# A change to a kernel

A Trainium2 kernel in Tile. Each change is traced through the code before it is run; then its result is given, and at the end why.

## The reference

~~~python
import numpy as np
import jax
import jax.numpy as jnp
def _softmax(x, axis=-1):
    return jax.nn.softmax(x, axis=axis)
def _gelu(x):
    return jax.nn.gelu(x, approximate=True)
def _silu(x):
    return jax.nn.silu(x)
def _sigmoid(x):
    return jax.nn.sigmoid(x)
def _layernorm(x, axis=-1, eps=1e-05):
    m = jnp.mean(x, axis=axis, keepdims=True)
    v = jnp.var(x, axis=axis, keepdims=True)
    return (x - m) / jnp.sqrt(v + eps)
def _scatter_add(tgt, idx, src, axis=0):
    return tgt.at[idx].add(src)
def _segment_sum(src, seg, n):
    return jax.ops.segment_sum(src, seg, n)
kernel_name = 'mk_prb_d1_jaxref_r2_d10c29'
def setup_inputs(seed: int=0):
    np.random.seed(seed)
    _w = jnp.asarray
    def _L0_attn_setup():
        import jax, jax.numpy as jnp
        import numpy as np
        B, S, D, H = (4, 1024, 512, 16)
        HD = D // H
        key = jax.random.key(seed)
        ks = jax.random.split(key, 5)
        s = 1.0 / np.sqrt(D)
        return {'x': jax.random.normal(ks[0], (B, S, D), dtype=jnp.float32), 'W_attn': jax.random.normal(ks[1], (D, 3 * D), dtype=jnp.float32) * s, 'b_attn': jnp.zeros((3 * D,), dtype=jnp.float32), 'W_proj': jax.random.normal(ks[2], (D, D), dtype=jnp.float32) * s, 'b_proj': jnp.zeros((D,), dtype=jnp.float32)}
    _L0_attn_in = _L0_attn_setup()
    def _L0_ffn_setup():
        import jax, jax.numpy as jnp
        import numpy as np
        BLOCK = 16
        _GRID = jnp.array([0.0, 0.5, 1.0, 1.5, 2.0, 3.0, 4.0, 6.0], dtype=jnp.float32)
        _MID = jnp.array([0.25, 0.75, 1.25, 1.75, 2.5, 3.5, 5.0], dtype=jnp.float32)
        def fp4_quant_dequant(x):
            shape = x.shape
            xb = x.reshape(shape[:-1] + (shape[-1] // BLOCK, BLOCK))
            scale = jnp.max(jnp.abs(xb), axis=-1, keepdims=True) / 6.0
            scale = jnp.maximum(scale, jnp.float32(1e-12))
            xn = xb / scale
            idx = jnp.searchsorted(_MID, jnp.abs(xn))
            q = _GRID[idx] * jnp.sign(xn) * scale
            return q.reshape(shape)
        def fp4_linear(x, w):
            xq = fp4_quant_dequant(x)
            wq = fp4_quant_dequant(w)
            return jnp.einsum('bsk,nk->bsn', xq, wq)
        key = jax.random.key(seed)
        k1, k2, k3, k4 = jax.random.split(key, 4)
        H, I = (512, 1408)
        x = jax.random.normal(k1, (4, 2048, H), dtype=jnp.float32)
        w_gate = jax.random.normal(k2, (I, H), dtype=jnp.float32) * 0.02
        w_up = jax.random.normal(k3, (I, H), dtype=jnp.float32) * 0.02
        w_down = jax.random.normal(k4, (H, I), dtype=jnp.float32) * 0.02
        return {'x': x, 'w_gate': w_gate, 'w_up': w_up, 'w_down': w_down}
    _L0_ffn_in = _L0_ffn_setup()
    _d = {'L0_attn_x': _L0_attn_in['x'], 'L0_attn_W_attn': _L0_attn_in['W_attn'], 'L0_attn_b_attn': _L0_attn_in['b_attn'], 'L0_attn_W_proj': _L0_attn_in['W_proj'], 'L0_attn_b_proj': _L0_attn_in['b_proj'], 'L0_ffn_w_gate': _L0_ffn_in['w_gate'], 'L0_ffn_w_up': _L0_ffn_in['w_up'], 'L0_ffn_w_down': _L0_ffn_in['w_down']}
    _x0 = _d['L0_attn_x']
    _d['L0_attn_x'] = jax.random.normal(jax.random.fold_in(jax.random.key(seed), 1), (8, 1024, 512), dtype=_x0.dtype)
    del _x0
    return _d
def reference(L0_attn_x, L0_attn_W_attn, L0_attn_b_attn, L0_attn_W_proj, L0_attn_b_proj, L0_ffn_w_gate, L0_ffn_w_up, L0_ffn_w_down):
    def _L0_attn_ref(x, W_attn, b_attn, W_proj, b_proj):
        import jax, jax.numpy as jnp
        import numpy as np
        B, S, D, H = (4, 1024, 512, 16)
        HD = D // H
        Bx, Sx, Dx = x.shape
        qkv = x @ W_attn + b_attn
        q, k, v = jnp.split(qkv, 3, axis=-1)
        q = q.reshape(Bx, Sx, H, HD).transpose(0, 2, 1, 3)
        k = k.reshape(Bx, Sx, H, HD).transpose(0, 2, 1, 3)
        v = v.reshape(Bx, Sx, H, HD).transpose(0, 2, 1, 3)
        att = jnp.einsum('bhqd,bhkd->bhqk', q, k) * HD ** (-0.5)
        causal = jnp.tril(jnp.ones((Sx, Sx), dtype=bool))
        att = jnp.where(causal[None, None], att, -jnp.inf)
        att = jax.nn.softmax(att, axis=-1)
        y = jnp.einsum('bhqk,bhkd->bhqd', att, v)
        y = y.transpose(0, 2, 1, 3).reshape(Bx, Sx, Dx)
        return y @ W_proj + b_proj
    def _L0_ffn_ref(x, w_gate, w_up, w_down):
        import jax, jax.numpy as jnp
        import numpy as np
        BLOCK = 16
        _GRID = jnp.array([0.0, 0.5, 1.0, 1.5, 2.0, 3.0, 4.0, 6.0], dtype=jnp.float32)
        _MID = jnp.array([0.25, 0.75, 1.25, 1.75, 2.5, 3.5, 5.0], dtype=jnp.float32)
        def fp4_quant_dequant(x):
            shape = x.shape
            xb = x.reshape(shape[:-1] + (shape[-1] // BLOCK, BLOCK))
            scale = jnp.max(jnp.abs(xb), axis=-1, keepdims=True) / 6.0
            scale = jnp.maximum(scale, jnp.float32(1e-12))
            xn = xb / scale
            idx = jnp.searchsorted(_MID, jnp.abs(xn))
            q = _GRID[idx] * jnp.sign(xn) * scale
            return q.reshape(shape)
        def fp4_linear(x, w):
            xq = fp4_quant_dequant(x)
            wq = fp4_quant_dequant(w)
            return jnp.einsum('bsk,nk->bsn', xq, wq)
        gate = fp4_linear(x, w_gate)
        y = fp4_linear(x, w_up)
        h = jax.nn.silu(gate) * y
        return fp4_linear(h, w_down)
    x = L0_attn_x
    xn = _layernorm(x, axis=-1)
    x = x + _L0_attn_ref(xn, L0_attn_W_attn, L0_attn_b_attn, L0_attn_W_proj, L0_attn_b_proj) + _L0_ffn_ref(xn, L0_ffn_w_gate, L0_ffn_w_up, L0_ffn_w_down)
    return x
_drawn_inputs = setup_inputs
def setup_inputs(seed=0):
    import zlib
    import numpy as np
    out = dict(_drawn_inputs(seed))
    spreads = {'L0_attn_b_attn': (0.0, 0.1), 'L0_attn_b_proj': (0.0, 0.1)}
    factors = {}
    for name, (base, spread) in spreads.items():
        noise = np.random.default_rng([zlib.crc32(name.encode()), seed]).standard_normal(out[name].shape)
        drawn = base * np.exp(spread * noise) if base else spread * noise
        out[name] = jnp.asarray(drawn.astype(out[name].dtype))
    for name, factor in factors.items():
        out[name] = (out[name] * factor).astype(out[name].dtype)
    return out
~~~

## The kernel

This version passes the check below.

~~~python
import itertools
from contextlib import ExitStack
import concourse.bass as bass
import concourse.tile as tile
from concourse import mybir
from concourse.masks import make_causal_mask, make_identity
from concourse._compat import with_exitstack
F32 = mybir.dt.float32
F32R = mybir.dt.float32r
BF16 = mybir.dt.bfloat16
I32 = mybir.dt.int32
AF = mybir.ActivationFunctionType
ALU = mybir.AluOpType
AX = mybir.AxisListType
PSUM = bass.MemoryType.PSUM
DRAM = bass.MemoryType.DRAM
P = 128
HEADS = 16
BLOCK = 16
EPS = 1e-5
MASKED = -1e30
@with_exitstack
def kernel_body(
    ctx: ExitStack,
    tc: tile.TileContext,
    x: bass.AP,
    w_attn: bass.AP,
    b_attn: bass.AP,
    w_proj: bass.AP,
    b_proj: bass.AP,
    w_gate: bass.AP,
    w_up: bass.AP,
    w_down: bass.AP,
    out: bass.AP,
):
    nc = tc.nc
    B, S, D = x.shape
    I = w_gate.shape[0]
    HD = D // HEADS
    NC = D // P
    NI = I // P
    NT = S // P
    QT = 2
    QW = QT * P
    HPC = P // HD
    HU = 2
    NU = HEADS // HU
    assert NU == NT
    QG = 4
    W = QG * P
    VW = HD + 1
    AHEAD = 10
    LAG = 5
    SCALE = HD**-0.5
    CW = 4 * P
    chunks = [(c, min(CW, I - c)) for c in range(0, I, CW)]
    const = ctx.enter_context(tc.tile_pool(name="const", bufs=1))
    p1 = ctx.enter_context(tc.tile_pool(name="p1", bufs=1))
    p2 = ctx.enter_context(tc.tile_pool(name="p2", bufs=2))
    p3 = ctx.enter_context(tc.tile_pool(name="p3", bufs=3))
    p4 = ctx.enter_context(tc.tile_pool(name="p4", bufs=4))
    p5 = ctx.enter_context(tc.tile_pool(name="p5", bufs=5))
    p8 = ctx.enter_context(tc.tile_pool(name="p8", bufs=8))
    dram = ctx.enter_context(tc.tile_pool(name="dram", bufs=3, space=DRAM))
    ps_g = ctx.enter_context(tc.tile_pool(name="ps_g", bufs=6, space=PSUM))
    ps_a = ctx.enter_context(tc.tile_pool(name="ps_a", bufs=1, space=PSUM))
    ident = const.tile([P, P], F32, name="ident")
    make_identity(nc, ident)
    mask = const.tile([P, P], F32, name="mask")
    make_causal_mask(nc, mask, mask_val=MASKED)
    power = const.tile([P, 1], F32, name="power")
    nc.gpsimd.memset(power, -0.5)
    pick_f = p1.tile([P, HPC, P], F32, name="full")
    pick = const.tile([P, HPC, P], F32R, name="pick")
    nc.gpsimd.memset(pick_f, 0.0)
    for k in range(HPC):
        nc.gpsimd.memset(pick_f[k * HD : (k + 1) * HD, k, :], 1.0)
    nc.vector.tensor_copy(pick, pick_f)
    shifts = []
    for k in range(2):
        sh = const.tile([P, QG, P], F32, name=f"shift{k}")
        nc.gpsimd.memset(sh, 0.0)
        shifts.append(sh)
    v_out = const.tile([P, QT, HEADS // 2, VW], F32, name="v")
    nc.gpsimd.memset(v_out, 1.0)
    bqk = const.tile([P, 2, NC], F32, name="bqk")
    bv = const.tile([P, NC], F32, name="bv")
    bp = const.tile([P, D], F32, name="bp")
    wgT = const.tile([P, NC, I], F32, name="wgT")
    wuT = const.tile([P, NC, I], F32, name="wuT")
    wdT = const.tile([P, NI, D], F32, name="wdT")
    wa_in = w_attn.rearrange("(c p) f -> p c f", p=P)
    wp_in = w_proj.rearrange("(c p) f -> p c f", p=P)
    clock = [0.0]
    waiting_list = []
    class Later:
        def __init__(self, us, action):
            self.due, self.action = clock[0] + us, action
            waiting_list.append(self)
        def now(self):
            if self.action is not None:
                action, self.action = self.action, None
                action()
    def passed(us):
        clock[0] += us
        for entry in [e for e in waiting_list if e.due <= clock[0]]:
            waiting_list.remove(entry)
            entry.now()
    class Ring:
        def __init__(self, pool, name, src):
            self.pool, self.name, self.src = pool, name, src
            self.cols = itertools.cycle(range(0, src.shape[2], 2 * P))
            self.loaded = []
        def load(self):
            col = next(self.cols)
            w = self.pool.tile([P, NC, 2 * P], F32, name=self.name)
            nc.sync.dma_start(out=w, in_=self.src[:, :, col : col + 2 * P])
            self.loaded.append(w)
        def take(self):
            return self.loaded.pop(0)
    ring_a = Ring(p2, "wa", wa_in)
    ring_p = Ring(p1, "wp", wp_in)
    def load_biases():
        nc.sync.dma_start(out=bv, in_=b_attn[2 * D : 3 * D].rearrange("(c p) -> p c", p=P))
        nc.sync.dma_start(out=bp, in_=b_proj.partition_broadcast(P))
        wide = p1.tile([P, NC, P], F32, name="xqT")
        nc.vector.tensor_copy(wide, bv.unsqueeze(2).broadcast_to([P, NC, P]))
        for half in range(2):
            wp = ring_p.take()
            pb = ps_g.tile([P, 2 * P], F32, name="g")
            for c in range(NC):
                nc.tensor.matmul(pb, lhsT=wide[:, c, :], rhs=wp[:, c, :], start=(c == 0), stop=(c == NC - 1))
            cols = slice(half * 2 * P, (half + 1) * 2 * P)
            nc.vector.tensor_tensor(bp[:, cols], pb, bp[:, cols], ALU.add)
            ring_p.load()
    def quantised(src, w, xs):
        nb = w // BLOCK
        blocks = lambda a: a.rearrange("p (n e) -> p n e", e=BLOCK)
        spread = lambda a: a.unsqueeze(2).broadcast_to([P, nb, BLOCK])
        scale = p4.tile([P, CW // BLOCK], F32, name="scale")[:, :nb]
        inv = p4.tile([P, CW // BLOCK], F32, name="inv")[:, :nb]
        nc.vector.tensor_reduce(scale, blocks(src), AX.X, ALU.max, apply_absolute_value=True)
        nc.vector.tensor_scalar(scale, scale, 1.0 / 6.0, 1e-12, ALU.mult, ALU.max)
        nc.vector.reciprocal(inv, scale)
        nc.vector.tensor_scalar_mul(inv, inv, 1.0 - 2.0**-24)
        step = p2.tile([P, CW], F32, name="step")[:, :w]
        nc.vector.tensor_tensor(blocks(xs), blocks(src), spread(inv), ALU.mult)
        nc.vector.tensor_scalar(
            step.bitcast(I32), xs.bitcast(I32), 0x7F800000, None, ALU.bitwise_and
        )
        nc.vector.tensor_scalar(step, step, 1.0, 1.5 * 2.0**22, ALU.max, ALU.mult)
        nc.vector.tensor_tensor(xs, xs, step, ALU.add)
        nc.vector.tensor_tensor(xs, xs, step, ALU.subtract)
        nc.vector.tensor_tensor(blocks(xs), blocks(xs), spread(scale), ALU.mult)
        return xs
    def transposed(dst, src, n, engine):
        pt = ps_g.tile([P, 512], F32, name="g")
        for i in range(n):
            nc.tensor.transpose(pt[:, i * P : (i + 1) * P], src[:, i * P : (i + 1) * P], ident)
        engine(dst, pt[:, : n * P].rearrange("p (n e) -> p n e", e=P))
    def weights_quantised():
        pieces = []
        for src, dst in ((w_gate, wgT), (w_up, wuT), (w_down, wdT)):
            rows, cols = src.shape
            for r in range(0, rows, P):
                for c in range(0, cols, CW):
                    pieces.append((src, dst, r, c, min(CW, cols - c)))
        def load(src, dst, r, c, w):
            raw = p3.tile([P, CW], F32, name="hid")[:, :w]
            nc.sync.dma_start(out=raw, in_=src[r : r + P, c : c + w])
            return raw
        loaded = [load(*piece) for piece in pieces[:2]]
        done = []
        for k, piece in enumerate(pieces):
            if k + 2 < len(pieces):
                loaded.append(load(*pieces[k + 2]))
            raw = loaded.pop(0)
            done.append((piece, quantised(raw, piece[4], raw)))
            yield 0.0
            if k > 0 or k == len(pieces) - 1:
                for (_, dst, r, c, w), wq in done[: 2 if k == len(pieces) - 1 else 1]:
                    transposed(dst[:, c // P : (c + w) // P, r : r + P], wq, w // P, nc.scalar.copy)
                done.pop(0)
            yield 0.5
    def load_tokens(tl):
        tl.xt = p2.tile([P, D], F32, name="xt")
        nc.sync.dma_start(out=tl.xt, in_=x[tl.b, tl.t * P : (tl.t + 1) * P, :])
    def normed(tl):
        xt = tl.xt
        stats = p4.tile([P, 6], F32, name="stats")
        mv = p4.tile([P, 2], F32, name="mv")
        rstd = p4.tile([P, 1], F32, name="rstd")
        nc.vector.bn_stats(stats, xt)
        nc.vector.bn_aggr(mv, stats)
        nc.vector.tensor_scalar_add(rstd, mv[:, 1:2], EPS)
        nc.gpsimd.tensor_tensor(rstd, rstd, power, ALU.pow)
        nc.vector.tensor_scalar(xt, xt, mv[:, 0:1], rstd, ALU.subtract, ALU.mult)
        if tl.n >= NT:
            tl.xs = quantised(xt, D, p1.tile([P, CW], F32, name="xs"))
    def prepare(tl):
        i = tl.t % QT
        if i == 0:
            tl.batch.xnT = p1.tile([P, NC, QW], F32, name="xnT")
        transposed(tl.batch.xnT[:, :, i * P : (i + 1) * P], tl.xt, NC, nc.scalar.copy)
        yield 0.5
        if tl.n >= NT:
            yield from keep_quantised(tl, tl.xs)
        if tl.n + 2 < N:
            load_tokens(tiles[tl.n + 2])
        if tl.n + 1 < N:
            normed(tiles[tl.n + 1])
        if i == QT - 1:
            yield from project(tl.batch, tl.t // QT)
    def prepare_late(tl):
        xt = p3.tile([P, D], F32, name="res")
        nc.sync.dma_start(out=xt, in_=x[tl.b, tl.t * P : (tl.t + 1) * P, :])
        tl.xt = xt
        yield 0.5
        normed(tl)
        xq = quantised(tl.xt, D, tl.xt)
        yield 2.0
        yield from keep_quantised(tl, xq)
    kept = []
    stored = []
    def settle(entries):
        while entries:
            entries.pop().now()
    def keep_quantised(tl, xq):
        settle(kept)
        xqT = p1.tile([P, NC, P], F32, name="xqT")
        transposed(xqT, xq, NC, nc.scalar.copy)
        tl.xq = dram.tile([P, NC, P], F32, name="xq_kept", bufs=AHEAD + LAG + 4)
        kept.append(Later(2.0, lambda: nc.sync.dma_start(out=tl.xq, in_=xqT)))
        yield 0.5
    def project(batch, g):
        xnT = batch.xnT
        for s in range(2):
            for f in range(0, NC, 2):
                wa = ring_a.take()
                pq = ps_g.tile([P, 2, QW], F32, name="g")
                for j in range(2):
                    for c in range(NC):
                        nc.tensor.matmul(
                            pq[:, j, :],
                            lhsT=wa[:, c, j * P : (j + 1) * P],
                            rhs=xnT[:, c, :],
                            start=(c == 0),
                            stop=(c == NC - 1),
                        )
                ring_a.load()
                settle(stored)
                full = p1.tile([P, 2, QW], F32, name="full")
                for j in range(2):
                    nc.scalar.activation(
                        full[:, j, :],
                        pq[:, j, :],
                        AF.Identity,
                        bias=bqk[:, s, f + j : f + j + 1],
                        scale=SCALE if s == 0 else 1.0,
                    )
                high = p1.tile([P, 2, QW], F32R, name="high")
                low = p1.tile([P, 2, QW], F32R, name="low")
                nc.vector.tensor_copy(high, full)
                nc.vector.tensor_tensor(low, full, high.bitcast(F32), ALU.subtract)
                def store(s=s, f=f, high=high, low=low):
                    for piece, part in ((0, high), (1, low)):
                        nc.sync.dma_start(
                            out=batch.qk[s, piece, f : f + 2, :, g * QW : (g + 1) * QW].rearrange("f p t -> p f t"),
                            in_=part.bitcast(F32),
                        )
                stored.append(Later(4.0, store))
                yield 3.4
        for f in range(0, NC, 2):
            wa = ring_a.take()
            pv = ps_g.tile([P, QT, 2 * P], F32, name="g")
            for i in range(QT):
                for c in range(NC):
                    nc.tensor.matmul(
                        pv[:, i, :],
                        lhsT=xnT[:, c, i * P : (i + 1) * P],
                        rhs=wa[:, c, :],
                        start=(c == 0),
                        stop=(c == NC - 1),
                    )
            ring_a.load()
            settle(stored)
            nc.scalar.copy(v_out[:, :, :, :HD], pv.rearrange("p i (h d) -> p i h d", d=HD))
            def store(h0=f * HPC):
                nc.sync.dma_start(
                    out=batch.v[g * QT : (g + 1) * QT, :, h0 : h0 + HEADS // 2, :].rearrange("t p h e -> p t h e"),
                    in_=v_out,
                )
            stored.append(Later(3.0, store))
            yield 3.4
    def load_half(un, h):
        f, r0 = un.u * HU // HPC, un.u * HU % HPC
        for name, s, pieces, lst in (("qs", 0, (0, 0, 1, 1), un.qs), ("ks", 1, (0, 1, 0, 1), un.ks)):
            tl = p5.tile([P, HU, W], F32R, name=name)
            for g, piece in enumerate(pieces):
                nc.sync.dma_start(
                    out=tl.bitcast(F32)[g * HD : (g + 1) * HD],
                    in_=un.batch.qk[s, piece, f, r0 * HD : (r0 + HU) * HD, h * W : (h + 1) * W].rearrange(
                        "(r d) t -> d r t", d=HD
                    ),
                )
            lst.append(tl)
    def load_values(un):
        for h in range(2):
            v = p4.tile([P, QG, HU, VW], F32, name="vs")
            nc.sync.dma_start(
                out=v,
                in_=un.batch.v[h * QG : (h + 1) * QG, :, un.u * HU : (un.u + 1) * HU, :].rearrange("t p h e -> p t h e"),
            )
            un.vs.append(v)
    def maxima(un):
        NK = NT * HU
        neg = p2.tile([P, NK], F32, name="neg")
        more = p2.tile([P, NK // 2], F32, name="more")
        for t in range(NT):
            Q, i = t // QG, t % QG
            for r in range(HU):
                k = t * HU + r
                for h in range(Q + 1):
                    n = W if h < Q else (i + 1) * P
                    sc = ps_g.tile([P, W], F32, name="g")
                    nc.tensor.matmul(
                        sc[:, :n],
                        lhsT=un.qs[Q][:, r, i * P : (i + 1) * P],
                        rhs=un.ks[h][:, r, :n],
                        start=True,
                        stop=True,
                    )
                    if h == Q:
                        nc.vector.tensor_tensor(sc[:, n - P : n], sc[:, n - P : n], mask, ALU.add)
                    dst = neg[:, k : k + 1] if h == 0 else more[:, k - NK // 2 : k - NK // 2 + 1]
                    nc.vector.tensor_reduce(dst, sc[:, :n], AX.X, ALU.max, negate=True)
                    yield n * 0.00044
        nc.vector.tensor_tensor(neg[:, NK // 2 :], neg[:, NK // 2 :], more, ALU.min)
        high = p2.tile([P, NK], F32R, name="neg_high")
        nc.vector.tensor_copy(high, neg)
        sh = shifts[un.n % 2]
        parts = sh.rearrange("p i (q r e) -> p q i r e", q=2, e=HD)
        as_parts = lambda a: a.rearrange("p (q i r) -> p q i r", q=2, r=HU)
        for q in range(2):
            nc.vector.tensor_copy(parts[:, q, :, :, 0], as_parts(high.bitcast(F32))[:, q])
            nc.vector.tensor_tensor(
                parts[:, q, :, :, 1], as_parts(neg)[:, q], as_parts(high.bitcast(F32))[:, q], ALU.subtract
            )
        yield 0.6
        pt = ps_g.tile([P, W], F32, name="g")
        for i in range(QG):
            nc.tensor.transpose(pt[:, i * P : (i + 1) * P], sh[:, i, :], ident)
        un.shT = p2.tile([P, W], F32R, name="shT")
        nc.scalar.copy(un.shT, pt)
        yield 0.5
    def weigh(un):
        f, r0 = un.u * HU // HPC, un.u * HU % HPC
        for Q in range(2):
            y = ps_a.tile([P, W], F32, name="y")
            last = (Q + 1) * QG - 1
            waiting = []
            def weighted():
                spent = 0.35
                for j, r, pr, q0 in waiting:
                    h, jj = j // QG, j % QG
                    nc.tensor.matmul(
                        y[r * 2 * HD : r * 2 * HD + VW, q0:],
                        lhsT=un.vs[h][:, jj, r, :],
                        rhs=pr[:, q0:],
                        start=(j == 0),
                        stop=(j == last),
                        skip_group_check=True,
                    )
                    spent += (W - q0) * 0.00088
                return spent
            for j in range(last + 1):
                h, jj = j // QG, j % QG
                q0 = jj * P if h == Q else 0
                fresh = []
                for r in range(HU):
                    w = ps_g.tile([P, W], F32, name="g")
                    nc.tensor.matmul(
                        w[:, q0:], lhsT=pick[:, Q * HU + r, :], rhs=un.shT[:, q0:], start=True, stop=False
                    )
                    nc.tensor.matmul(
                        w[:, q0:],
                        lhsT=un.ks[h][:, r, jj * P : (jj + 1) * P],
                        rhs=un.qs[Q][:, r, q0:],
                        start=False,
                        stop=True,
                    )
                    pr = p8.tile([P, W], F32, name="pr")
                    nc.scalar.activation(pr[:, q0:], w[:, q0:], AF.Exp)
                    if h == Q:
                        nc.gpsimd.affine_select(
                            out=pr[:, q0 : q0 + P],
                            in_=pr[:, q0 : q0 + P],
                            compare_op=ALU.is_ge,
                            fill=0.0,
                            base=0,
                            pattern=[[1, P]],
                            channel_multiplier=-1,
                        )
                    fresh.append((j, r, pr, q0))
                yield (W - q0) * 0.00044 * 4
                if j % 2 == 1 and waiting:
                    yield weighted()
                    waiting = []
                waiting += fresh
            yield weighted()
            yu = p2.tile([P, W], F32, name="yu")
            for r in range(HU):
                nc.scalar.copy(yu[r * 2 * HD : r * 2 * HD + VW, :], y[r * 2 * HD : r * 2 * HD + VW, :])
            def store(Q=Q, yu=yu):
                for r in range(HU):
                    rows = (r0 + r) * HD
                    nc.sync.dma_start(
                        out=un.batch.y[f, rows : rows + HD, Q * W : (Q + 1) * W],
                        in_=yu[r * 2 * HD : r * 2 * HD + HD, :],
                    )
                    nc.sync.dma_start(
                        out=un.batch.sums[un.u, r : r + 1, Q * W : (Q + 1) * W],
                        in_=yu[r * 2 * HD + HD : r * 2 * HD + VW, :],
                    )
                if Q == 1:
                    Later(8.0, invert)
            Later(4.0, store)
            yield 0.0
        def invert():
            flat = HU * S // P
            over = lambda a: a.rearrange("r (p e) -> (r p) e", e=flat)
            z = p2.tile([P, flat], F32, name="z")
            nc.sync.dma_start(out=z, in_=over(un.batch.sums[un.u]))
            nc.vector.reciprocal(z, z)
            Later(12.0, lambda: nc.sync.dma_start(out=over(un.batch.inverses[un.u]), in_=z))
    def network(tiles):
        def turn(job):
            job.hqT = p2.tile([P, CW // P, P], F32, name="hqT")
            transposed(job.hqT[:, : job.w // P, :], job.hq, job.w // P, nc.scalar.copy)
            yield 0.5
        def down(job):
            tl = job.tl
            if job.i0 == 0:
                tl.acc = ps_a.tile([P, D], F32, name="acc")
                tl.xr = p3.tile([P, D], F32, name="res")
                nc.sync.dma_start(out=tl.xr, in_=x[tl.b, tl.t * P : (tl.t + 1) * P, :])
                nc.gpsimd.tensor_tensor(tl.xr, tl.xr, bp, ALU.add)
            for j in range(job.w // P):
                i = job.i0 // P + j
                nc.tensor.matmul(
                    tl.acc, lhsT=job.hqT[:, j, :], rhs=wdT[:, i, :], start=(i == 0), stop=(i == NI - 1)
                )
                if j % 2 == 1 or j == job.w // P - 1:
                    yield 0.86 * (j % 2 + 1)
            if i == NI - 1:
                xr = tl.xr
                nc.vector.tensor_tensor(xr, tl.acc, xr, ALU.add)
                tl.part = dram.tile([P, D], F32, name="part_kept", bufs=NT + 6)
                Later(8.0, lambda: nc.sync.dma_start(out=tl.part, in_=xr))
            yield 0.1
        def product(job, wT):
            job.g = ps_g.tile([P, CW], F32, name="g")
            for c in range(NC):
                nc.tensor.matmul(
                    job.g[:, : job.w],
                    lhsT=job.tl.xqT[:, c, :],
                    rhs=wT[:, c, job.i0 : job.i0 + job.w],
                    start=(c == 0),
                    stop=(c == NC - 1),
                )
            return 3.4 * job.w / CW
        def gated(job):
            job.hid = p3.tile([P, CW], F32, name="hid")[:, : job.w]
            nc.scalar.activation(job.hid, job.g[:, : job.w], AF.Silu)
        def hidden(job):
            nc.vector.tensor_tensor(job.hid, job.hid, job.g[:, : job.w], ALU.mult)
            job.hq = quantised(job.hid, job.w, job.hid)
        def load(tl):
            tl.xqT = p3.tile([P, NC, P], F32, name="xqT_in")
            nc.sync.dma_start(out=tl.xqT, in_=tl.xq)
        def jobs():
            load(tiles[0])
            for tl, following in zip(tiles, tiles[1:] + [None]):
                if following is not None:
                    Later(4.0, lambda following=following: load(following))
                for i0, w in chunks:
                    yield Job(tl, i0, w)
        stream = jobs()
        older = []
        while True:
            pair = [job for job in (next(stream, None), next(stream, None)) if job is not None]
            if not pair and not older:
                return
            if pair:
                yield sum([product(job, wgT) for job in pair])
            for job in pair:
                gated(job)
            if older:
                yield from down(older[0])
            for k, job in enumerate(pair):
                spent = product(job, wuT)
                hidden(job)
                yield spent
                if k == 0 and older[1:]:
                    yield from turn(older[1])
            if older[1:]:
                if not pair:
                    yield from turn(older[1])
                yield from down(older[1])
            if pair:
                yield 0.5
                yield from turn(pair[0])
            older = pair
    def finish(tl):
        t = tl.t
        def load_part():
            part = p3.tile([P, D], F32, name="res")
            nc.sync.dma_start(out=part, in_=tl.part)
            return part
        yT = p1.tile([P, NC, P], F32, name="yT")
        nc.sync.dma_start(out=yT, in_=tl.batch.y[:, :, t * P : (t + 1) * P].rearrange("f p t -> p f t"))
        inv = p1.tile([P, NC, P], F32, name="inv_y")
        for r in range(HPC):
            nc.sync.dma_start(
                out=inv[r * HD : (r + 1) * HD],
                in_=tl.batch.inverses.rearrange("u h t -> (u h) t")
                .rearrange("(f r) t -> r f t", r=HPC)[r, :, t * P : (t + 1) * P]
                .partition_broadcast(HD),
            )
        nc.vector.tensor_tensor(yT, yT, inv, ALU.mult)
        yield 3.0
        part = load_part() if tl.part is not None else None
        for half in range(2):
            po = ps_g.tile([P, 2 * P], F32, name="g")
            cols = slice(half * 2 * P, (half + 1) * 2 * P)
            wp = ring_p.take()
            for c in range(NC):
                nc.tensor.matmul(po, lhsT=yT[:, c, :], rhs=wp[:, c, :], start=(c == 0), stop=(c == NC - 1))
            ring_p.load()
            if part is None:
                part = load_part()
            nc.vector.tensor_tensor(part[:, cols], po, part[:, cols], ALU.add)
            yield 1.7
        Later(6.0, lambda: nc.sync.dma_start(out=out[tl.b, t * P : (t + 1) * P, :], in_=part))
    class Batch:
        def __init__(self):
            self.qk = dram.tile([2, 2, NC, P, S], F32, name="qk_kept")
            self.v = dram.tile([NT, P, HEADS, VW], F32, name="v_kept")
            self.y = dram.tile([NC, P, S], F32, name="y_kept")
            self.sums = dram.tile([NU, HU, S], F32, name="sums_kept")
            self.inverses = dram.tile([NU, HU, S], F32, name="inv_kept")
    class Job:
        def __init__(self, tl, i0, w):
            self.tl, self.i0, self.w = tl, i0, w
    class Tile:
        def __init__(self, n):
            self.n, self.b, self.t = n, n // NT, n % NT
            self.part = None
    class Unit:
        def __init__(self, n):
            self.n, self.b, self.u = n, n // NU, n % NU
            self.qs, self.ks, self.vs = [], [], []
    def run(step):
        for cost in step:
            passed(cost)
    def merge(streams):
        live = [[0.0, total, step] for step, total in streams]
        while live:
            s = min(live, key=lambda s: s[0] / s[1])
            try:
                cost = next(s[2])
                s[0] += cost
                passed(cost)
            except StopIteration:
                live.remove(s)
    def up_to(step, total):
        spent = 0.0
        while spent < total:
            try:
                cost = next(step)
            except StopIteration:
                return
            spent += cost
            yield cost
    N = B * NT
    tiles = [Tile(n) for n in range(N)]
    units = [Unit(n) for n in range(N)]
    batches = []
    def begin(n):
        tl = tiles[n]
        if tl.t == 0:
            batches.append(Batch())
        tl.batch = batches[tl.b]
        return prepare(tl)
    with tc.manual_schedule(
        engines={mybir.EngineType.PE, mybir.EngineType.Activation, mybir.EngineType.SP}
    ):
        load_tokens(tiles[0])
        load_tokens(tiles[1])
        nc.sync.dma_start(out=bqk, in_=b_attn[0 : 2 * D].rearrange("(s c p) -> p s c", p=P, c=NC))
        nc.vector.tensor_scalar_mul(bqk[:, 0, :], bqk[:, 0, :], SCALE)
        ring_a.load()
        ring_a.load()
        normed(tiles[0])
        PIECES = sum((w.shape[0] // P) * -(-w.shape[1] // CW) for w in (w_gate, w_up, w_down))
        EARLY = PIECES // 3
        weights_steps = weights_quantised()
        head = itertools.chain(*[begin(n) for n in range(NT)])
        merge([(head, 10.7 * NT), (up_to(weights_steps, EARLY * 0.5), EARLY * 0.5)])
        for un in units:
            un.batch = None
        for n in range(3):
            units[n].batch = batches[0]
        ring_p.load()
        for n, h in ((0, 0), (0, 1), (1, 0)):
            load_half(units[n], h)
        load_values(units[0])
        net = network(tiles)
        TILE = sum(2 * 3.4 * w / CW + w / P * 0.86 + 0.85 for _, w in chunks)
        def first_maxima():
            yield 3.0
            yield from maxima(units[0])
        merge([(itertools.chain(begin(NT), begin(NT + 1)), 22.0), (first_maxima(), 8.0)])
        load_biases()
        for n in range(N):
            streams = []
            if n + 2 < N:
                units[n + 2].batch = batches[units[n + 2].b]
            def loads(n=n):
                if n + 1 < N:
                    load_half(units[n + 1], 1)
                if n + 2 < N:
                    load_half(units[n + 2], 0)
                if n + 1 < N:
                    load_values(units[n + 1])
            Later(1.0, loads)
            if n + AHEAD < N:
                streams.append((begin(n + AHEAD), 21.5 if n % QT == QT - 1 else 4.0))
            if n >= NT + 1:
                streams.append((finish(tiles[n - NT - 1]), 6.4))
            streams.append((weigh(units[n]), 19.0))
            if n >= LAG:
                streams.append((up_to(net, TILE), TILE))
            else:
                part = (PIECES - EARLY) / LAG * 0.5
                streams.append((up_to(weights_steps, part + 0.01), part))
                for tl in tiles[n * NT // LAG : (n + 1) * NT // LAG]:
                    streams.append((prepare_late(tl), 1.5))
            if n + 1 < N:
                streams.append((maxima(units[n + 1]), 6.5))
            merge(streams)
        left = [finish(tiles[n]) for n in range(N - NT - 1, N)]
        for n in range(N - LAG, N):
            count = 1 if n in (N - LAG, N - 1) else 2
            some, left = left[:count], left[count:]
            merge([(up_to(net, TILE), TILE), (itertools.chain(*some), 6.4 * count)])
        next(left[0])
        run(net)
        for step in left:
            run(step)
        passed(100.0)
_INS = [
    "L0_attn_x",
    "L0_attn_W_attn",
    "L0_attn_b_attn",
    "L0_attn_W_proj",
    "L0_attn_b_proj",
    "L0_ffn_w_gate",
    "L0_ffn_w_up",
    "L0_ffn_w_down",
]
_OUTS = [((8, 1024, 512), "float32")]
def kernel(**inputs):
    import numpy as _np
    import concourse.bacc as _bacc
    import concourse.tile as _tile
    from concourse import mybir as _mybir
    from concourse.bass_utils import run_bass_kernel_spmd as _run
    nc = _bacc.Bacc("TRN2", target_bir_lowering=False, num_devices=1)
    arrays, args = {}, []
    for name in _INS:
        a = _np.ascontiguousarray(inputs[name])
        arrays[f"in_{name}_dram"] = a
        args.append(nc.dram_tensor(f"in_{name}_dram", a.shape, _mybir.dt.from_np(a.dtype), kind="ExternalInput").ap())
    for i, (shape, dtype) in enumerate(_OUTS):
        dt = _mybir.dt.from_np(_np.dtype(dtype))
        args.append(nc.dram_tensor(f"out_{i}_dram", shape, dt, kind="ExternalOutput").ap())
    with _tile.TileContext(nc) as tc:
        kernel_body(tc, *args)
    r = _run(nc, [arrays], core_ids=[0])
    got = tuple(r.results[0][f"out_{i}_dram"] for i in range(len(_OUTS)))
    return got[0]
~~~

## The check

Each version is built for the chip and then run in the instruction-level simulator with its race detector on. The run must end, and the outputs must be finite and agree with the reference within bounds. A version can fail by a data race, a semaphore race, a deadlock, NaN or inf, wrong values, a read of memory that it has not written, or a refusal by the build. The simulator fills memory that was never written with NaN and refuses most reads of bytes that still belong to an earlier tile. Tile gives a tile its slot at its first write; tiles of one tag take their slots in the order in which the code first writes them, while other ready work may be reordered; a deadlock over slots is found when the kernel is built.

## Change 1, to the kernel above

~~~diff
--- before.py
+++ after.py
@@ -50,7 +50,7 @@
     W = QG * P
     VW = HD + 1
     AHEAD = 10
-    LAG = 5
+    LAG = 8
     SCALE = HD**-0.5
     CW = 4 * P
     chunks = [(c, min(CW, I - c)) for c in range(0, I, CW)]
@@ -61,7 +61,7 @@
     p4 = ctx.enter_context(tc.tile_pool(name="p4", bufs=4))
     p5 = ctx.enter_context(tc.tile_pool(name="p5", bufs=5))
     p8 = ctx.enter_context(tc.tile_pool(name="p8", bufs=8))
-    dram = ctx.enter_context(tc.tile_pool(name="dram", bufs=3, space=DRAM))
+    dram = ctx.enter_context(tc.tile_pool(name="dram", bufs=4, space=DRAM))
     ps_g = ctx.enter_context(tc.tile_pool(name="ps_g", bufs=6, space=PSUM))
     ps_a = ctx.enter_context(tc.tile_pool(name="ps_a", bufs=1, space=PSUM))
     ident = const.tile([P, P], F32, name="ident")
@@ -107,18 +107,22 @@
             waiting_list.remove(entry)
             entry.now()
     class Ring:
-        def __init__(self, pool, name, src):
-            self.pool, self.name, self.src = pool, name, src
+        def __init__(self, pool, name, src, count=None):
+            self.pool, self.name, self.src, self.count = pool, name, src, count
             self.cols = itertools.cycle(range(0, src.shape[2], 2 * P))
             self.loaded = []
         def load(self):
+            if self.count is not None:
+                self.count -= 1
+                if self.count < 0:
+                    return
             col = next(self.cols)
             w = self.pool.tile([P, NC, 2 * P], F32, name=self.name)
             nc.sync.dma_start(out=w, in_=self.src[:, :, col : col + 2 * P])
             self.loaded.append(w)
         def take(self):
             return self.loaded.pop(0)
-    ring_a = Ring(p2, "wa", wa_in)
+    ring_a = Ring(p2, "wa", wa_in, B * NT // QT * 3 * D // (2 * P))
     ring_p = Ring(p1, "wp", wp_in)
     def load_biases():
         nc.sync.dma_start(out=bv, in_=b_attn[2 * D : 3 * D].rearrange("(c p) -> p c", p=P))
@@ -133,7 +137,7 @@
             cols = slice(half * 2 * P, (half + 1) * 2 * P)
             nc.vector.tensor_tensor(bp[:, cols], pb, bp[:, cols], ALU.add)
             ring_p.load()
-    def quantised(src, w, xs):
+    def quantised(src, w, xs, spreader=None):
         nb = w // BLOCK
         blocks = lambda a: a.rearrange("p (n e) -> p n e", e=BLOCK)
         spread = lambda a: a.unsqueeze(2).broadcast_to([P, nb, BLOCK])
@@ -144,14 +148,15 @@
         nc.vector.reciprocal(inv, scale)
         nc.vector.tensor_scalar_mul(inv, inv, 1.0 - 2.0**-24)
         step = p2.tile([P, CW], F32, name="step")[:, :w]
-        nc.vector.tensor_tensor(blocks(xs), blocks(src), spread(inv), ALU.mult)
+        spreader = spreader or nc.vector
+        spreader.tensor_tensor(blocks(xs), blocks(src), spread(inv), ALU.mult)
         nc.vector.tensor_scalar(
             step.bitcast(I32), xs.bitcast(I32), 0x7F800000, None, ALU.bitwise_and
         )
         nc.vector.tensor_scalar(step, step, 1.0, 1.5 * 2.0**22, ALU.max, ALU.mult)
         nc.vector.tensor_tensor(xs, xs, step, ALU.add)
         nc.vector.tensor_tensor(xs, xs, step, ALU.subtract)
-        nc.vector.tensor_tensor(blocks(xs), blocks(xs), spread(scale), ALU.mult)
+        spreader.tensor_tensor(blocks(xs), blocks(xs), spread(scale), ALU.mult)
         return xs
     def transposed(dst, src, n, engine):
         pt = ps_g.tile([P, 512], F32, name="g")
@@ -175,7 +180,7 @@
             if k + 2 < len(pieces):
                 loaded.append(load(*pieces[k + 2]))
             raw = loaded.pop(0)
-            done.append((piece, quantised(raw, piece[4], raw)))
+            done.append((piece, quantised(raw, piece[4], raw, nc.gpsimd)))
             yield 0.0
             if k > 0 or k == len(pieces) - 1:
                 for (_, dst, r, c, w), wq in done[: 2 if k == len(pieces) - 1 else 1]:
@@ -433,6 +438,9 @@
             nc.sync.dma_start(out=z, in_=over(un.batch.sums[un.u]))
             nc.vector.reciprocal(z, z)
             Later(12.0, lambda: nc.sync.dma_start(out=over(un.batch.inverses[un.u]), in_=z))
+    def load(tl):
+        tl.xqT = p3.tile([P, NC, P], F32, name="xqT_in")
+        nc.sync.dma_start(out=tl.xqT, in_=tl.xq)
     def network(tiles):
         def turn(job):
             job.hqT = p2.tile([P, CW // P, P], F32, name="hqT")
@@ -455,7 +463,7 @@
             if i == NI - 1:
                 xr = tl.xr
                 nc.vector.tensor_tensor(xr, tl.acc, xr, ALU.add)
-                tl.part = dram.tile([P, D], F32, name="part_kept", bufs=NT + 6)
+                tl.part = dram.tile([P, D], F32, name="part_kept", bufs=NT + 8)
                 Later(8.0, lambda: nc.sync.dma_start(out=tl.part, in_=xr))
             yield 0.1
         def product(job, wT):
@@ -468,18 +476,15 @@
                     start=(c == 0),
                     stop=(c == NC - 1),
                 )
-            return 3.4 * job.w / CW
+                if c % 2 == 1:
+                    yield 1.7 * job.w / CW
         def gated(job):
             job.hid = p3.tile([P, CW], F32, name="hid")[:, : job.w]
             nc.scalar.activation(job.hid, job.g[:, : job.w], AF.Silu)
         def hidden(job):
             nc.vector.tensor_tensor(job.hid, job.hid, job.g[:, : job.w], ALU.mult)
             job.hq = quantised(job.hid, job.w, job.hid)
-        def load(tl):
-            tl.xqT = p3.tile([P, NC, P], F32, name="xqT_in")
-            nc.sync.dma_start(out=tl.xqT, in_=tl.xq)
         def jobs():
-            load(tiles[0])
             for tl, following in zip(tiles, tiles[1:] + [None]):
                 if following is not None:
                     Later(4.0, lambda following=following: load(following))
@@ -491,16 +496,15 @@
             pair = [job for job in (next(stream, None), next(stream, None)) if job is not None]
             if not pair and not older:
                 return
-            if pair:
-                yield sum([product(job, wgT) for job in pair])
+            for job in pair:
+                yield from product(job, wgT)
             for job in pair:
                 gated(job)
             if older:
                 yield from down(older[0])
             for k, job in enumerate(pair):
-                spent = product(job, wuT)
+                yield from product(job, wuT)
                 hidden(job)
-                yield spent
                 if k == 0 and older[1:]:
                     yield from turn(older[1])
             if older[1:]:
@@ -511,6 +515,7 @@
                 yield 0.5
                 yield from turn(pair[0])
             older = pair
+    resident = []
     def finish(tl):
         t = tl.t
         def load_part():
@@ -533,10 +538,11 @@
         for half in range(2):
             po = ps_g.tile([P, 2 * P], F32, name="g")
             cols = slice(half * 2 * P, (half + 1) * 2 * P)
-            wp = ring_p.take()
+            wp = resident[half] if resident else ring_p.take()
             for c in range(NC):
                 nc.tensor.matmul(po, lhsT=yT[:, c, :], rhs=wp[:, c, :], start=(c == 0), stop=(c == NC - 1))
-            ring_p.load()
+            if not resident:
+                ring_p.load()
             if part is None:
                 part = load_part()
             nc.vector.tensor_tensor(part[:, cols], po, part[:, cols], ALU.add)
@@ -573,15 +579,16 @@
                 passed(cost)
             except StopIteration:
                 live.remove(s)
-    def up_to(step, total):
+    def up_to(step, total, over=[0.0]):
+        total += over[0]
         spent = 0.0
         while spent < total:
-            try:
-                cost = next(step)
-            except StopIteration:
+            cost = next(step, None)
+            if cost is None:
                 return
             spent += cost
             yield cost
+        over[0] = total - spent
     N = B * NT
     tiles = [Tile(n) for n in range(N)]
     units = [Unit(n) for n in range(N)]
@@ -603,10 +610,10 @@
         ring_a.load()
         normed(tiles[0])
         PIECES = sum((w.shape[0] // P) * -(-w.shape[1] // CW) for w in (w_gate, w_up, w_down))
-        EARLY = PIECES // 3
+        EARLY = PIECES // 2
         weights_steps = weights_quantised()
         head = itertools.chain(*[begin(n) for n in range(NT)])
-        merge([(head, 10.7 * NT), (up_to(weights_steps, EARLY * 0.5), EARLY * 0.5)])
+        merge([(head, 10.7 * NT), (up_to(weights_steps, EARLY * 0.5, [0.0]), EARLY * 0.5)])
         for un in units:
             un.batch = None
         for n in range(3):
@@ -622,7 +629,13 @@
             yield from maxima(units[0])
         merge([(itertools.chain(begin(NT), begin(NT + 1)), 22.0), (first_maxima(), 8.0)])
         load_biases()
+        late = [0.01]
         for n in range(N):
+            if n == N - AHEAD + 1:
+                for half in range(2):
+                    wp = p2.tile([P, NC, 2 * P], F32, name="wa")
+                    nc.sync.dma_start(out=wp, in_=wp_in[:, :, half * 2 * P : (half + 1) * 2 * P])
+                    resident.append(wp)
             streams = []
             if n + 2 < N:
                 units[n + 2].batch = batches[units[n + 2].b]
@@ -636,28 +649,28 @@
             Later(1.0, loads)
             if n + AHEAD < N:
                 streams.append((begin(n + AHEAD), 21.5 if n % QT == QT - 1 else 4.0))
-            if n >= NT + 1:
-                streams.append((finish(tiles[n - NT - 1]), 6.4))
+            if n >= LAG + 2:
+                streams.append((finish(tiles[n - LAG - 2]), 6.4))
             streams.append((weigh(units[n]), 19.0))
             if n >= LAG:
                 streams.append((up_to(net, TILE), TILE))
             else:
                 part = (PIECES - EARLY) / LAG * 0.5
-                streams.append((up_to(weights_steps, part + 0.01), part))
+                streams.append((up_to(weights_steps, part, late), part))
+                if n == LAG - 1:
+                    Later(20.0, lambda: load(tiles[0]))
                 for tl in tiles[n * NT // LAG : (n + 1) * NT // LAG]:
                     streams.append((prepare_late(tl), 1.5))
             if n + 1 < N:
                 streams.append((maxima(units[n + 1]), 6.5))
             merge(streams)
-        left = [finish(tiles[n]) for n in range(N - NT - 1, N)]
-        for n in range(N - LAG, N):
-            count = 1 if n in (N - LAG, N - 1) else 2
-            some, left = left[:count], left[count:]
-            merge([(up_to(net, TILE), TILE), (itertools.chain(*some), 6.4 * count)])
-        next(left[0])
+        for n in range(N, N + LAG):
+            some = [finish(tiles[m]) for m in ([n - LAG - 2] if n == N else []) + [n - LAG - 1]]
+            merge([(up_to(net, TILE), TILE), (itertools.chain(*some), 6.4 * len(some))])
+        end = finish(tiles[N - 1])
+        passed(next(end))
         run(net)
-        for step in left:
-            run(step)
+        run(end)
         passed(100.0)
 _INS = [
     "L0_attn_x",
~~~

### Trace

1. Hunks in order.
 - LAG 5→8. `xq_kept` gets 10+8+4 = 22 bufs.
 - Pool `dram` goes from 3 to 4 bufs.
 - `Ring` gets a count; ring_a is limited.
 - `quantised` gets `spreader`; weight pieces use gpsimd.
 - `load(tl)` moves out of `network`, and tile 0's load becomes a `Later(20.0, ...)`.
 - `part_kept` goes to 16 bufs.
 - `product` becomes a generator that yields per two matmuls.
 - `resident` holds two `wa` tiles with w_proj halves.
 - `up_to` carries its overshoot in `over`.
 - EARLY goes from 11 to 17 pieces.
 - The loop calls `finish` for tile n-10. The tail is n = 64..71, with finish(54) and finish(55) at 64, then finish(n-9).

2. Ring count. B*NT//QT*3*D//(2P) = 32*3*512//256 = 192. `project` takes 2*2+2 = 6 and runs 32 times, so 192 takes. Two loads come up front and one after each take, and the last two return early. Every take finds a loaded tile.

3. Resident. At n = 55, are all `wa` slots free? The last `begin(n + AHEAD)` is n = 53 (tile 63), and `merge` drains it. All 192 takes are issued, so two new tiles fit tag `wa` with 2 bufs and [P, NC, 256]. `resident[half]` holds columns half*256, the same columns the ring supplied. Tile orders the DMA after the last matmul on the slot. Closed.

4. GpSimd multiplication. Operands are `raw`, `inv` and `scale`, all SBUF fp32; no PSUM is touched. `load` fills `raw` by DMA first, and Tile adds the semaphores between Vector and GpSimd. Legal.

5. Weights. Pieces: 11+11+12 = 34. EARLY 17 costs 8.5 with a private `[0.0]`. Later there are eight shares of 1.0625 with `late=[0.01]`, total 8.51, against 17 steps of 0.5. All 34 pieces are transposed by the end of n = 7, before the network's first matmul at n = 8.

6. xq tiles. Writes come in the order 8, 9, then 10..17 mixed with late tiles 0..7: 18 by the end of n = 7. At n = 12 there are 23 written and tiles 0..5 loaded, so about 17 are live. With the old LAG too, tile 0 is loaded before tile 8, which is written first. `load(tiles[0])` is due 20 us into n = 7, after the late tiles' stores have been queued or within a merge worth far more than 20. `settle(kept)` or the 2 us due time covers them. No stop here.

7. Batch tags. Batch b's qk is first stored around n = 8b-9. Batch b-4's last use is finish of tile 8b-25, at n = 8b-15. So batch b-4 is finished before batch b is stored.

8. `part_kept`: is it written before `load_part` reads it? The write is `Later(8.0, lambda: nc.sync.dma_start(out=tl.part, in_=xr))`, issued 8 us of `clock` after `tl.part = dram.tile(...)`. The read is `part = load_part() if tl.part is not None else None`, which tests only that the name is set. So the store must have come due first.
 The network's schedule needs numbers. A 512 job costs 6.8+3.44+0.85 = 11.09, a 384 job 5.1+2.58+0.85 = 8.53, so TILE = 30.71 equals the real cost of a tile. The old `up_to` overshot every trip, so the network crept ahead; now `total += over[0]` takes that back. Iteration n therefore starts at the first yield point at or after 30.71*(n-8).

9. Main loop, finish(m) at n = m+10. Tile m's last `down` comes about 13 us beyond 30.71*(m+1), thus inside iteration m+9. That leaves roughly 17 us of network, plus other streams' costs, before n = m+10. The store is queued first. Sound up to tile 54.

10. Tail at n = 64, finish(55) = m+9. It is chained behind finish(54) with total 12.8. Its second step waits until network fraction 9.4/12.8 = 0.734, i.e. 22.55 us. Tile 55 sets `part` at about 13.4 us, and the two streams pass more than 8 us in between. The store precedes the read.

11. Tail at n = 65, finish(56) alone, total 6.4, m even. Offsets are from 30.71*57.
 - Its last job 170 (384 wide) is `older[0]` of the round after pair (170, 171). The earlier round's last yield points are -0.17, 1.55, 3.27, 3.37, 3.87, 4.37, so the iteration starts at 1.55.
 - Gate products reach 6.07, 7.77, 9.045, 10.32. `down` reaches 12.04, 12.90. On the next resume `tl.part` is set and the store is put off by 8 us; then 0.1 → 13.0.
 - In local terms `part` is set at 12.90-1.55 = 11.35.
 - finish(56) ran its first step early and yielded 3.0, fraction 3.0/6.4 = 0.469; it is picked again once the network exceeds 0.469*30.71 = 14.4.
 - The network then goes 11.45, 13.15, 14.85. At 14.85 finish(56) resumes.
 - Clock passed since `part` was set: 0.1+1.7+1.7 = 3.5, under 8. The entry is still in `waiting_list`.
 
 So `load_part()` issues `nc.sync.dma_start(out=part, in_=tl.part)` ahead of the only write of that tile.

12. Does something flush the pending store? `settle` is called only for `kept` and `stored`; this entry is only in `waiting_list`, so only `passed` runs it. SP is in the manually scheduled engines, so the code's order stands. At the read there is no earlier writer for a dependency to name. The fresh `part_kept` tile has no written bytes.

13. An odd tile as a cross-check: m = 57 at n = 66 starts at 0.08. Its `down` of `older[1]` sets `part` at local 13.42, then 0.1, 0.5, 0.5 give 14.52 > 14.4. Only 1.1 us has passed. The same early read occurs; 58..62 repeat the two patterns.

14. The last tile: `passed(next(end))`, then `run(net)`, then `run(end)`. The 63rd part is set near the end of the network. If no 8 us follow, `run(end)` reads it early too; the remaining work after that point is only the final small yields. Same class of fault, met later.

15. Weighing. Rings, slots, GpSimd operands and resident weights hold. The certain fault is the tail: removing the network's drift and calling finish(n-9) lets `load_part` run before the 8 us delayed store, first for tile 56. The numbers are fixed in the Python schedule, so no hardware timing can rescue it. The forecast is a read of a tile that nothing has written yet; a NaN, or a build stop on the missing writer, is the less likely name for it.

Verdict before the run: it reads memory that it has not written, or goes out of bounds (chance of passing: 5 in 100).

### Result

The version produced NaN or inf.

~~~text
NonfiniteError: part_kept_34844 has 65536 nan elements, 100%
~~~

## Trying a fix

Step 11 already found this fault. The message names a `part_kept` tile of which all 65536 elements, 128 by 512, are NaN. The repair must issue the pending `Later(8.0, ...)` store before `load_part` reads, at whatever clock, covering steps 13 and 14 too.

~~~diff
--- before.py
+++ after.py
@@ -465,5 +465,5 @@
                 nc.vector.tensor_tensor(xr, tl.acc, xr, ALU.add)
                 tl.part = dram.tile([P, D], F32, name="part_kept", bufs=NT + 8)
-                Later(8.0, lambda: nc.sync.dma_start(out=tl.part, in_=xr))
+                tl.keep = Later(8.0, lambda: nc.sync.dma_start(out=tl.part, in_=xr))
             yield 0.1
         def product(job, wT):
@@ -521,4 +521,5 @@
         def load_part():
             part = p3.tile([P, D], F32, name="res")
+            tl.keep.now()
             nc.sync.dma_start(out=part, in_=tl.part)
             return part
~~~

`now()` runs the store at most once, so every load of a partial sum follows its write in the code and gets a dependency on it. The store comes only earlier, which frees its `res` slot sooner and leaves the clock alone. It waits for a Vector add whose matmuls are already issued, so a new deadlock is unlikely. What remains is a fault that the NaN hid, in the resident weights or the GpSimd quantising, for instance. Chance of passing: 88 in 100.

The patched version passed the check.

The run bears out that the early read was the fault: with the store issued before the load, the outputs agree; it was not run on a chip. This cures the fault and adds only the order that the data needs. It gives up the rest of the 8 us delay where `finish` comes early. `load(tl)` reads `tl.xq` behind a like `Later(2.0, ...)` and still rests on the hand-set clock, as does the load of `inverses`. No run tested the other hunks alone.

## Why change 1 failed

The deciding rule is that Tile finds dependencies from the accesses in the order in which the code issues them, so a load can depend only on a store issued before it. SP, which is under `tc.manual_schedule`, also keeps that order. That `tl.part` is set says nothing of the store.

In the kernel before the change, finishes lagged further behind in the main loop, and dropped overshoot let the network run ahead; that this covered its tail too is likely. The message does not say which tile it means; tile 56 is likely, as the first. A chip would be harmed too (not run): the load would add whatever the tile's DRAM bytes held to the output.

The trace in hindsight. The cause was right; steps 8, 11 and 12 decided it, and steps 9 and 10 hold for the tiles they clear.

Step 15 is false in "a NaN, or a build stop on the missing writer, is the less likely name for it": the run reported NaN.

Step 14 left tile 63 conditional, and it is false that only small yields remain: the carried overshoot makes `part` fall inside n = 71, after which the last `yield 0.1` and the 3.0 of `passed(next(end))` pass. That is 3.1, under 8, so that read is early too, and `tl.keep.now()` covers it.

The kernel before the change and the patched version each write more `xq_kept` tiles than its `bufs` before tile 8, the first written, is loaded, and both pass. The patched version keeps the rings, slots, GpSimd operands and resident weights, so those closings stand for the simulator.

To carry over. When a change moves a consumer closer to its producer in a hand-timed schedule, compare the store's delay with the clock passed before the load, in the tail trips too. A test that the tile's name is set does not show that its write has been issued.
